# A change to a kernel

A Trainium2 kernel in Tile for eight cores. Each change is traced through the code before it is run; then its result is given, and at the end why.

## The inputs

From the reference program:

~~~python
kernel_name = 'mk_seq_preln_d1_jaxref_r8_1265df'
~~~

The reference program's inputs, by name, type and shape, before any split over the cores:

~~~text
L0_attn_normalized_resid_pre: bfloat16 [16, 512, 128]
L0_attn_Qs: bfloat16 [16, 128, 64]
L0_attn_Qbs: bfloat16 [16, 64]
L0_attn_Ks: bfloat16 [16, 128, 64]
L0_attn_Kbs: bfloat16 [16, 64]
L0_attn_Vs: bfloat16 [16, 128, 64]
L0_attn_Vbs: bfloat16 [16, 64]
L0_attn_O: bfloat16 [16, 64, 128]
L0_attn_Ob: bfloat16 [128]
L0_ffn_w_gate: bfloat16 [352, 128]
L0_ffn_w_up: bfloat16 [352, 128]
L0_ffn_w_down: bfloat16 [128, 352]
~~~

## The kernel

This version passes the check below.

~~~python
import contextlib
import concourse.bass as bass
from concourse import mybir
from concourse.masks import make_identity
ALU = mybir.AluOpType
ACTF = mybir.ActivationFunctionType
X = mybir.AxisListType.X
BF = mybir.dt.bfloat16
F32 = mybir.dt.float32
F16 = mybir.dt.float16
FR = mybir.dt.float32r
I32 = mybir.dt.int32
H, D, K = 16, 128, 64
NB, S = 2, 512
I = 352
TWO22 = float(2 ** 22)
def input_shard_spec():
    return {"L0_attn_normalized_resid_pre": (("core_a", "core_b", "hbm"), None, None)}
def kernel(tc, ins, outs):
    nc = tc.nc
    x = ins["L0_attn_normalized_resid_pre"]
    Wq, Wk, Wv, O = (ins["L0_attn_" + n] for n in ("Qs", "Ks", "Vs", "O"))
    bq, bk, bv, ob = (ins["L0_attn_" + n] for n in ("Qbs", "Kbs", "Vbs", "Ob"))
    wg, wu, wd = (ins["L0_ffn_" + n] for n in ("w_gate", "w_up", "w_down"))
    out = outs[0]
    with contextlib.ExitStack() as es:
        cst = es.enter_context(tc.tile_pool(name="cst", bufs=1))
        wk1 = es.enter_context(tc.tile_pool(name="wk1", bufs=1))
        wk2 = es.enter_context(tc.tile_pool(name="wk2", bufs=2))
        psS = es.enter_context(tc.tile_pool(name="psS", bufs=2, space=bass.MemoryType.PSUM))
        psZ = es.enter_context(tc.tile_pool(name="psZ", bufs=2, space=bass.MemoryType.PSUM))
        psM = es.enter_context(tc.tile_pool(name="psM", bufs=2, space=bass.MemoryType.PSUM))
        x_sb = cst.tile([128, NB, 4, D], BF, name="x_sb")
        wq_sb = wk1.tile([128, H, K], BF, name="wq_sb")
        wk_sb = wk1.tile([128, H, K], BF, name="wk_sb", tag="wk_sb")
        wv_sb = wk1.tile([128, H, K], BF, name="wv_sb", tag="wv_sb")
        o_sb = cst.tile([128, 8, D], BF, name="o_sb")
        nc.sync.dma_start(out=x_sb[:, 0], in_=x[0].rearrange("(t p) d -> p t d", p=128))
        bqk_sb = cst.tile([24, D], BF, name="bqk_sb")
        for g in range(2):
            hs = slice(8 * g, 8 * g + 8)
            nc.scalar.dma_start(out=wq_sb[:, hs], in_=Wq[hs].rearrange("h d k -> d h k"))
            nc.sync.dma_start(out=wk_sb[:, hs], in_=Wk[hs].rearrange("h d k -> d h k"))
        for j, t in enumerate((bq, bk, bv)):
            nc.scalar.dma_start(out=bqk_sb[8 * j:8 * j + 8, :], in_=t[:, :].rearrange("(a h) k -> a (h k)", h=2))
        for g in range(2):
            hs = slice(8 * g, 8 * g + 8)
            nc.sync.dma_start(out=wv_sb[:, hs], in_=Wv[hs].rearrange("h d k -> d h k"))
        nc.sync.dma_start(out=x_sb[:, 1], in_=x[1].rearrange("(t p) d -> p t d", p=128))
        nc.scalar.dma_start(out=o_sb[:], in_=O[:, :, :].rearrange("(a h) k d -> (h k) a d", h=2))
        ob_sb = cst.tile([128, D], BF, name="ob_sb")
        nc.sync.dma_start(out=ob_sb[:], in_=ob[:].unsqueeze(0).to_broadcast([128, D]))
        wf = cst.tile([128, 1120], BF, name="wf")
        nc.vector.memset(wf[:, 0:768], 0.0)
        for j, w in ((0, wg), (1, wu)):
            nc.sync.dma_start(out=wf[:, 384 * j:384 * j + 256].rearrange("p (t d) -> p t d", t=2),
                              in_=w[0:256, :].rearrange("(t p) d -> p t d", p=128))
            nc.scalar.dma_start(out=wf[0:96, 384 * j + 256:384 * j + 384], in_=w[256:352, :])
        nc.sync.dma_start(out=wf[:, 768:1120], in_=wd[:, :])
        ident = cst.tile([128, 128], BF, name="ident")
        make_identity(nc, ident[:])
        identr = cst.tile([128, 128], FR, name="identr")
        nc.vector.tensor_copy(identr[:], ident[:])
        identh = cst.tile([128, 128], F16, name="identh")
        nc.gpsimd.tensor_copy(identh[:], ident[:])
        mhalf = cst.tile([128, 8], F32, name="mhalf")
        nc.gpsimd.memset(mhalf[:], -0.5)
        maskT = cst.tile([128, 4, 128], BF, name="maskT")
        nc.gpsimd.memset(maskT[:], 0.0)
        nc.gpsimd.affine_select(out=maskT[:], in_=maskT[:], compare_op=ALU.is_ge, fill=-1e30, base=0,
                                pattern=[[0, 4], [1, 128]], channel_multiplier=-1)
        vaug = cst.tile([128, NB * 4, H, 66], FR, name="vaug")
        ones = cst.tile([128, 256], BF, name="ones")
        nc.vector.memset(ones[:], 1.0)
        nc.gpsimd.tensor_copy(vaug[:, :, :, K:66].rearrange("p t h k -> p (t h) k"),
                              ones[:].rearrange("p (a k) -> p a k", k=2))
        def ln_stats(srcs, tag):
            n = len(srcs)
            st = wk2.tile([128, n, 6], F32, name="st" + tag, tag="st" + tag)
            mv = wk2.tile([128, n, 2], F32, name="mv" + tag, tag="mv" + tag)
            for i, s in enumerate(srcs):
                nc.vector.bn_stats(st[:, i], s)
            for i in range(n):
                nc.vector.bn_aggr(mv[:, i], st[:, i])
            ve = wk2.tile([128, n], F32, name="ve" + tag, tag="ve" + tag)
            nc.vector.tensor_scalar(ve[:], mv[:, :, 1], 1e-5, None, op0=ALU.add)
            rs = wk2.tile([128, n], F32, name="rs" + tag, tag="rs" + tag)
            nc.gpsimd.tensor_tensor(rs[:], ve[:], mhalf[:, 0:n], op=ALU.pow)
            return mv, rs
        xnT = cst.tile([128, NB, S], FR, name="xnT")
        def ln1(b):
            mv, rs = ln_stats([x_sb[:, b, t] for t in range(4)], "a")
            xn = wk1.tile([128, 4, D], FR, name="xn", tag="xn")
            for t in range(4):
                nc.vector.tensor_scalar(xn[:, t], x_sb[:, b, t], mv[:, t, 0:1], rs[:, t:t + 1],
                                        op0=ALU.subtract, op1=ALU.mult)
            pT = psM.tile([128, 4, 128], FR, name="pT", tag="m")
            for t in range(4):
                nc.tensor.transpose(pT[:, t], xn[:, t], identr[:])
            nc.scalar.copy(xnT[:, b].rearrange("p (t q) -> p t q", t=4), pT[:])
        wqr = cst.tile([128, H, K], FR, name="wqr")
        wkr = cst.tile([128, H, K], FR, name="wkr")
        wvr = cst.tile([128, H, K], FR, name="wvr")
        orr = cst.tile([128, 8, D], FR, name="orr")
        qTs = cst.tile([128, NB, 8, S], FR, name="qTs")
        kTs = cst.tile([128, NB, 8, S], FR, name="kTs")
        bqkT = cst.tile([128, 24], F32, name="bqkT")
        def qkproj(b, hp):
            for dst, w, o in ((qTs, wqr, 0), (kTs, wkr, 8)):
                pp = psM.tile([128, 512], F32, name="pp", tag="m")
                nc.tensor.matmul(pp[:], lhsT=w[:, 2 * hp:2 * hp + 2].rearrange("p h k -> p (h k)"), rhs=xnT[:, b],
                                 start=True, stop=True)
                if o == 0:
                    nc.vector.tensor_scalar(dst[:, b, hp], pp[:], bqkT[:, o + hp:o + hp + 1], None, op0=ALU.add)
                else:
                    nc.scalar.activation(dst[:, b, hp], pp[:], ACTF.Identity, bias=bqkT[:, o + hp:o + hp + 1])
        def vproj(b, t):
            for c in range(2):
                pv = psM.tile([128, 512], F32, name="pv", tag="m")
                nc.tensor.matmul(pv[:], lhsT=xnT[:, b, t * 128:(t + 1) * 128],
                                 rhs=wvr[:, 8 * c:8 * c + 8].rearrange("p h k -> p (h k)"), start=True, stop=True)
                dst = vaug[:, b * 4 + t, 8 * c:8 * c + 8, 0:K]
                if c == 0:
                    nc.vector.tensor_copy(dst, pv[:].rearrange("p (h k) -> p h k", k=K))
                else:
                    nc.scalar.copy(dst, pv[:].rearrange("p (h k) -> p h k", k=K))
        def pairs_per_slot(qb):
            return {0: 4, 1: 2, 2: 1, 3: 1}[qb]
        def slot_scores(b, qb, hps):
            W = (qb + 1) * 128
            n = len(hps)
            ps = psS.tile([128, 2, 512], F32, name="ps", tag="s")
            for i, hp in enumerate(hps):
                for kb in range(qb + 1):
                    o = i * W + kb * 128
                    for par in range(2):
                        pr = slice(64 * par, 64 * par + 64)
                        nc.tensor.matmul(ps[:, par, o:o + 128], lhsT=kTs[pr, b, hp, kb * 128:kb * 128 + 128],
                                         rhs=qTs[pr, b, hp, qb * 128:qb * 128 + 128],
                                         start=(i == 0 and kb == 0), stop=False, skip_group_check=True)
            for par in range(2):
                dst = ps[:, par, 0:n * W].rearrange("p (n w) -> p n w", n=n)[:, :, qb * 128:qb * 128 + 128]
                nc.tensor.matmul(dst, lhsT=ident[:], rhs=maskT[:, 0:n], start=False, stop=True, skip_group_check=True)
            P = wk2.tile([128, 2, 512], FR, name="P", tag="P")
            nc.scalar.activation(P[:, :, 0:n * W], ps[:, :, 0:n * W], ACTF.Exp, scale=0.125)
            return P
        zcur = {}
        rl_all = cst.tile([128, NB * 4, H], F32, name="rl_all")
        def slot_av(b, qb, hps, P, post):
            W = (qb + 1) * 128
            for i, hp in enumerate(hps):
                g, gi = divmod(hp, 3)
                npair = 3 if g < 2 else 2
                if gi == 0:
                    zcur[0] = psZ.tile([128, 6, 66], F32, name="pz", tag="z")
                pz = zcur[0]
                for par in range(2):
                    for kb in range(qb + 1):
                        o = i * W + kb * 128
                        nc.tensor.matmul(pz[:, gi * 2 + par], lhsT=P[:, par, o:o + 128],
                                         rhs=vaug[:, b * 4 + kb, 2 * hp + par], start=(kb == 0), stop=(kb == qb))
                if gi == npair - 1:
                    nh = 2 * npair
                    rl = rl_all[:, b * 4 + qb, 6 * g:6 * g + nh]
                    nc.vector.reciprocal(rl, pz[:, 0:nh, 64])
                    zn = wk2.tile([128, 6, K], FR, name="zn", tag="zn")
                    nc.vector.tensor_tensor(zn[:, 0:nh], pz[:, 0:nh, 0:K], rl.unsqueeze(2).to_broadcast([128, nh, K]),
                                            op=ALU.mult)
                    post(g, npair, zn)
        x2 = cst.tile([128, NB, 4, D], F32, name="x2")
        ybf = cst.tile([128, 8, D], BF, name="ybf")
        def make_post(b, qb, q):
            zT = wk2.tile([128, 8, 128], FR, name="zT", tag="zT")
            def post(g, npair, zn):
                def f():
                    pT = psM.tile([128, 3, 128], FR, name="pTz", tag="m")
                    for j in range(npair):
                        nc.tensor.transpose(pT[:, j], zn[:, 2 * j:2 * j + 2].rearrange("p h k -> p (h k)"), identr[:])
                    nc.scalar.copy(zT[:, 3 * g:3 * g + npair], pT[:, 0:npair])
                q.append(f)
                if g == 2:
                    def o():
                        po = psM.tile([128, 128], F32, name="po", tag="m")
                        for hp in range(8):
                            nc.tensor.matmul(po[:], lhsT=zT[:, hp], rhs=orr[:, hp], start=(hp == 0), stop=(hp == 7))
                        nc.vector.tensor_tensor(x2[:, b, qb], po[:], x2[:, b, qb], op=ALU.add)
                    q.append(o)
            return post
        def quant_steps(src, ncol, dst, tag, tie=1.0):
            nb = ncol // 16
            v = {}
            r3 = lambda ap: ap.rearrange("p (n j) -> p n j", j=16)
            def s1():
                am = wk2.tile([128, nb], F32, name="am" + tag, tag="am" + tag)
                nc.vector.tensor_reduce(am[:], r3(src), axis=X, op=ALU.max, apply_absolute_value=True)
                s22 = wk2.tile([128, nb], F32, name="s22" + tag, tag="s22" + tag)
                nc.vector.tensor_scalar(s22[:], am[:], 2.0 ** -22 / 6.0 / tie, 1e-12 * 2.0 ** -22, op0=ALU.mult, op1=ALU.max)
                iv = wk2.tile([128, nb], F32, name="iv" + tag, tag="iv" + tag)
                nc.vector.reciprocal(iv[:], s22[:])
                v["ns"] = wk2.tile([128, nb], F32, name="ns" + tag, tag="ns" + tag)
                nc.vector.tensor_scalar(v["ns"][:], am[:], -1.0 / 6.0, -1e-12, op0=ALU.mult, op1=ALU.min)
                v["Y"] = wk1.tile([128, ncol], F32, name="Y" + tag, tag="Y" + tag)
                nc.gpsimd.tensor_tensor(r3(v["Y"][:]), r3(src), iv[:].unsqueeze(2).to_broadcast([128, nb, 16]), op=ALU.mult)
            def s2():
                Y = v["Y"]
                y = wk1.tile([128, ncol], F32, name="y" + tag, tag="y" + tag)
                nc.scalar.mul(y[:], Y[:], 2.0 ** -22)
                nc.vector.tensor_scalar(Y[:].bitcast(I32), Y[:].bitcast(I32), 0x7FFFFFFF, None, op0=ALU.bitwise_and)
                nc.vector.scalar_tensor_tensor(y[:], Y[:], TWO22 + 2.0, y[:], op0=ALU.max, op1=ALU.add)
                r = wk1.tile([128, ncol], BF, name="r" + tag, tag="r" + tag)
                nc.vector.scalar_tensor_tensor(r[:], Y[:], TWO22 + 2.0, y[:], op0=ALU.max, op1=ALU.subtract)
                nc.gpsimd.tensor_tensor(r3(dst), r3(r[:]), v["ns"][:].unsqueeze(2).to_broadcast([128, nb, 16]), op=ALU.mult)
            return [s1, s2]
        wgT = cst.tile([128, 384], F16, name="wgT")
        wuT = cst.tile([128, 384], F16, name="wuT")
        wdT = cst.tile([128, 3, 128], F16, name="wdT")
        wfq = wk1.tile([128, 1120], F16, name="wfq", tag="wk_sb")
        def wprep_steps():
            def tr(j, dst):
                def f():
                    pw = psM.tile([128, 3, 128], F16, name="pw", tag="m")
                    for t in range(3):
                        n = 128 if (t < 2 or j < 2) else 96
                        nc.tensor.transpose(pw[0:n, t], wfq[:, 384 * j + 128 * t:384 * j + 128 * t + n], identh[:])
                    if j < 2:
                        nc.vector.tensor_copy(dst[:].rearrange("p (t q) -> p t q", t=3), pw[:])
                    else:
                        nc.vector.tensor_copy(dst[:, 0:2], pw[:, 0:2])
                        nc.vector.tensor_copy(dst[0:96, 2], pw[0:96, 2])
                return f
            out = []
            for c in range(2):
                sl = slice(560 * c, 560 * c + 560)
                out += quant_steps(wf[:, sl], 560, wfq[:, sl], "h", tie=1.0 - 2.0 ** -19)
            return out + [tr(0, wgT), tr(1, wuT), tr(2, wdT)]
        evs = [cst.tile([128, 8, n, D], BF, name="ev%d" % i) for i, n in enumerate((2, 2, 2, 1, 1))]
        def ffn_steps(u, blks, cc):
            n = len(blks)
            v = {}
            steps = []
            def f1():
                v["ln"] = ln_stats([x2[:, b, t] for b, t in blks], "f")
            def f2():
                mv, rs = v["ln"]
                for i, (b, t) in enumerate(blks):
                    nc.vector.tensor_scalar(xn2[:, i], x2[:, b, t], mv[:, i, 0:1], rs[:, i:i + 1],
                                            op0=ALU.subtract, op1=ALU.mult)
            xn2 = wk2.tile([128, n, D], F32, name="xn2", tag="xn2")
            xq = wk2.tile([128, n, D], F16, name="xq", tag="xq")
            steps += [f1, f2]
            steps += quant_steps(xn2[:].rearrange("p t d -> p (t d)"), n * D, xq[:].rearrange("p t d -> p (t d)"), "x")
            xqT = wk2.tile([128, n, 128], F16, name="xqT", tag="xqT")
            def f3():
                pT = psM.tile([128, n, 128], F16, name="pTx", tag="m")
                for i in range(n):
                    nc.tensor.transpose(pT[:, i], xq[:, i], identh[:])
                nc.scalar.copy(xqT[:], pT[:])
            steps.append(f3)
            h = wk1.tile([128, n, I], F32, name="h", tag="h")
            def f4(i):
                def f():
                    pg = psM.tile([128, 512], F32, name="pg", tag="m")
                    nc.tensor.matmul(pg[:, 0:I], lhsT=xqT[:, i], rhs=wgT[:, 0:I], start=True, stop=True)
                    pu = psM.tile([128, 512], F32, name="pu", tag="m")
                    nc.tensor.matmul(pu[:, 0:I], lhsT=xqT[:, i], rhs=wuT[:, 0:I], start=True, stop=True)
                    th = wk2.tile([128, I], F32, name="th", tag="th")
                    nc.scalar.activation(th[:], pg[:, 0:I], ACTF.Tanh, scale=0.5)
                    nc.vector.scalar_tensor_tensor(th[:], th[:], 1.0, pg[:, 0:I], op0=ALU.add, op1=ALU.mult)
                    nc.vector.scalar_tensor_tensor(h[:, i], th[:], 0.5, pu[:, 0:I], op0=ALU.mult, op1=ALU.mult)
                return f
            steps += [f4(i) for i in range(n)]
            hq = wk1.tile([128, n, I], F16, name="hq", tag="hq")
            steps += quant_steps(h[:].rearrange("p t i -> p (t i)"), n * I, hq[:].rearrange("p t i -> p (t i)"), "h")
            def f5(i):
                def f():
                    pT = psM.tile([128, 3, 128], F16, name="pTh", tag="m")
                    for c in range(3):
                        m = 128 if c < 2 else 96
                        nc.tensor.transpose(pT[0:m, c], hq[:, i, c * 128:c * 128 + m], identh[:])
                    hqT = wk2.tile([128, 3, 128], F16, name="hqT", tag="hqT")
                    nc.vector.tensor_copy(hqT[:, 0:2], pT[:, 0:2])
                    nc.vector.tensor_copy(hqT[0:96, 2], pT[0:96, 2])
                    v["hqT"] = hqT
                return f
            def f6(i):
                b, t = blks[i]
                def f():
                    hqT = v["hqT"]
                    po = psM.tile([128, 128], F32, name="pd", tag="m")
                    for c in range(3):
                        m = 128 if c < 2 else 96
                        nc.tensor.matmul(po[:], lhsT=hqT[0:m, c], rhs=wdT[0:m, c], start=(c == 0), stop=(c == 2))
                    nc.vector.tensor_tensor(ybf[:, base + i], po[:], x2[:, b, t], op=ALU.add)
                return f
            base = (0, 2, 4, 6, 7)[u]
            for i in range(n):
                steps += [f5(i), f6(i)]
            def f7():
                ev = evs[u]
                cc.remote_dma_broadcast_einops(ev[:].rearrange("p r t d -> p r (t d)"),
                                               ybf[:, base:base + n].rearrange("p t d -> p (t d)"),
                                               remote_sem=cc.sems[u], repeat="R p f -> S p R f")
                cc.wait_inc(cc.sems[u], 16, acquire=[ev[:]])
                for i, (b, t) in enumerate(blks):
                    eng = (nc.sync, nc.scalar)[i] if u == 4 else nc.sync
                    eng.dma_start(out=out[:, t * 128:t * 128 + 128, :].rearrange("(r b) p d -> b p r d", b=2)[b],
                                  in_=ev[:, :, i])
            steps.append(f7)
            return steps
        ln1(0)
        for g in range(2):
            hs = slice(8 * g, 8 * g + 8)
            nc.vector.tensor_copy(wqr[:, hs], wq_sb[:, hs])
            nc.gpsimd.tensor_copy(wkr[:, hs], wk_sb[:, hs])
        psb = psM.tile([128, 24], BF, name="psb", tag="m")
        nc.tensor.transpose(psb[:], bqk_sb[:], ident[0:24, 0:24])
        nc.vector.tensor_copy(bqkT[:], psb[:])
        nc.vector.tensor_copy(wvr[:, 0:8], wv_sb[:, 0:8])
        nc.gpsimd.tensor_copy(wvr[:, 8:16], wv_sb[:, 8:16])
        for hp in range(8):
            qkproj(0, hp)
            if hp == 3:
                ln1(1)
        vproj(0, 0)
        nc.gpsimd.tensor_copy(orr[:], o_sb[:])
        def cvec_step():
            pt = psM.tile([128, 128], F32, name="pt", tag="m")
            bvT = wk1.tile([128, 8, 128], BF, name="bvT", tag="wv_sb")
            nc.vector.tensor_copy(bvT[:], bqkT[:, 16:24].unsqueeze(2).to_broadcast([128, 8, 128]))
            for j in range(8):
                nc.tensor.matmul(pt[:], lhsT=bvT[:, j], rhs=o_sb[:, j], start=(j == 0), stop=(j == 7))
            cvec = cst.tile([128, D], F32, name="cvec")
            nc.vector.tensor_tensor(cvec[:], pt[:], ob_sb[:], op=ALU.add)
            nc.gpsimd.tensor_tensor(x2[:].rearrange("p b t d -> p (b t) d"), x_sb[:].rearrange("p b t d -> p (b t) d"),
                                    cvec[:].unsqueeze(1).to_broadcast([128, NB * 4, D]), op=ALU.add)
        blocks = [(0, 0), (0, 1), (1, 0), (1, 1), (0, 2), (1, 2), (0, 3), (1, 3)]
        with tc.collective(replica_groups=[list(range(8))], shared_outs=[e[:] for e in evs], sems=5) as cc:
            qa, qb_, qf = [], [], []
            qa += [lambda: vproj(0, 1), cvec_step]
            qa += [(lambda hp=hp: qkproj(1, hp)) for hp in range(8)]
            qa += [(lambda t=t: vproj(1, t)) for t in range(2)]
            qa += [lambda: vproj(0, 2), lambda: vproj(1, 2), lambda: vproj(0, 3), lambda: vproj(1, 3)]
            wp = wprep_steps()
            pend = []
            ffn_after = {1: (0, [(0, 0), (0, 1)]), 3: (1, [(1, 0), (1, 1)]), 5: (2, [(0, 2), (1, 2)]),
                         6: (3, [(0, 3)]), 7: (4, [(1, 3)])}
            need_a = {2: 12, 4: 16}
            na = len(qa)
            def run(q, k):
                for _ in range(min(k, len(q))):
                    q.pop(0)()
            prev = None
            for bi, (b, qb) in enumerate(blocks):
                if bi == 2:
                    run(qa, max(0, 12 - (na - len(qa))))
                if bi == 4:
                    run(qa, len(qa))
                post = make_post(b, qb, qb_)
                npp = pairs_per_slot(qb)
                for s in range(0, 8, npp):
                    hps = list(range(s, s + npp))
                    P = slot_scores(b, qb, hps)
                    if prev is not None:
                        slot_av(*prev)
                    prev = (b, qb, hps, P, post)
                    run(qa, 2 if bi < 2 else 1)
                    run(qb_, 1)
                    if bi >= 1:
                        run(wp, 1)
                    run(qf, 2)
                if bi - 1 in ffn_after:
                    pass
                slot_av(*prev)
                prev = None
                run(qb_, len(qb_))
                if bi in ffn_after:
                    u, blks = ffn_after[bi]
                    if u == 0:
                        run(wp, len(wp))
                    qf += ffn_steps(u, blks, cc)
            run(qf, len(qf))
~~~

## The check

Each version is built for the chip and then run in the instruction-level simulator with its race detector on. The run must end, and the outputs must be finite and agree with the reference within bounds. A version can fail by a data race, a semaphore race, a deadlock, NaN or inf, wrong values, a read of memory that it has not written, or a refusal by the build. The simulator fills memory that was never written with NaN and refuses most reads of bytes that still belong to an earlier tile. Tile gives a tile its slot at its first write; tiles of one tag take their slots in the order in which the code first writes them, while other ready work may be reordered; a deadlock over slots is found when the kernel is built.

## Change 1, to the kernel above

~~~diff
--- before.py
+++ after.py
@@ -35,28 +35,32 @@
         wk_sb = wk1.tile([128, H, K], BF, name="wk_sb", tag="wk_sb")
         wv_sb = wk1.tile([128, H, K], BF, name="wv_sb", tag="wv_sb")
         o_sb = cst.tile([128, 8, D], BF, name="o_sb")
+        ms = es.enter_context(tc.manual_schedule())
+        warm = cst.tile([128, 512], BF, name="warm")
+        nc.vector.memset(warm[:], 0.5)
+        bqk_sb = cst.tile([24, D], BF, name="bqk_sb")
+        ob_sb = cst.tile([128, D], BF, name="ob_sb")
+        wf = cst.tile([128, 1120], BF, name="wf")
+        nc.vector.memset(wf[:, 0:768], 0.0)
         nc.sync.dma_start(out=x_sb[:, 0], in_=x[0].rearrange("(t p) d -> p t d", p=128))
-        bqk_sb = cst.tile([24, D], BF, name="bqk_sb")
-        for g in range(2):
-            hs = slice(8 * g, 8 * g + 8)
-            nc.scalar.dma_start(out=wq_sb[:, hs], in_=Wq[hs].rearrange("h d k -> d h k"))
-            nc.sync.dma_start(out=wk_sb[:, hs], in_=Wk[hs].rearrange("h d k -> d h k"))
+        nc.scalar.dma_start(out=wq_sb[:], in_=Wq[:, :, :].rearrange("h d k -> d h k"))
+        nc.sync.dma_start(out=wk_sb[:], in_=Wk[:, :, :].rearrange("h d k -> d h k"))
         for j, t in enumerate((bq, bk, bv)):
             nc.scalar.dma_start(out=bqk_sb[8 * j:8 * j + 8, :], in_=t[:, :].rearrange("(a h) k -> a (h k)", h=2))
-        for g in range(2):
-            hs = slice(8 * g, 8 * g + 8)
-            nc.sync.dma_start(out=wv_sb[:, hs], in_=Wv[hs].rearrange("h d k -> d h k"))
+        nc.sync.dma_start(out=wv_sb[:], in_=Wv[:, :, :].rearrange("h d k -> d h k"))
         nc.sync.dma_start(out=x_sb[:, 1], in_=x[1].rearrange("(t p) d -> p t d", p=128))
-        nc.scalar.dma_start(out=o_sb[:], in_=O[:, :, :].rearrange("(a h) k d -> (h k) a d", h=2))
-        ob_sb = cst.tile([128, D], BF, name="ob_sb")
+        nc.sync.dma_start(out=o_sb[:], in_=O[:, :, :].rearrange("(a h) k d -> (h k) a d", h=2))
         nc.sync.dma_start(out=ob_sb[:], in_=ob[:].unsqueeze(0).to_broadcast([128, D]))
-        wf = cst.tile([128, 1120], BF, name="wf")
-        nc.vector.memset(wf[:, 0:768], 0.0)
         for j, w in ((0, wg), (1, wu)):
             nc.sync.dma_start(out=wf[:, 384 * j:384 * j + 256].rearrange("p (t d) -> p t d", t=2),
                               in_=w[0:256, :].rearrange("(t p) d -> p t d", p=128))
-            nc.scalar.dma_start(out=wf[0:96, 384 * j + 256:384 * j + 384], in_=w[256:352, :])
+            nc.sync.dma_start(out=wf[0:96, 384 * j + 256:384 * j + 384], in_=w[256:352, :])
         nc.sync.dma_start(out=wf[:, 768:1120], in_=wd[:, :])
+        dumy = cst.tile([128, 8], F32, name="dumy")
+        nc.scalar.activation(dumy[:], warm[:, 0:8], ACTF.Exp)
+        pw0 = psS.tile([128, 2, 512], F32, name="pw0", tag="s")
+        for i in range(12):
+            nc.tensor.matmul(pw0[:, i % 2], lhsT=warm[:, 0:128], rhs=warm[:], start=True, stop=True)
         ident = cst.tile([128, 128], BF, name="ident")
         make_identity(nc, ident[:])
         identr = cst.tile([128, 128], FR, name="identr")
@@ -72,8 +76,6 @@
         vaug = cst.tile([128, NB * 4, H, 66], FR, name="vaug")
         ones = cst.tile([128, 256], BF, name="ones")
         nc.vector.memset(ones[:], 1.0)
-        nc.gpsimd.tensor_copy(vaug[:, :, :, K:66].rearrange("p t h k -> p (t h) k"),
-                              ones[:].rearrange("p (a k) -> p a k", k=2))
         def ln_stats(srcs, tag):
             n = len(srcs)
             st = wk2.tile([128, n, 6], F32, name="st" + tag, tag="st" + tag)
@@ -88,12 +90,18 @@
             nc.gpsimd.tensor_tensor(rs[:], ve[:], mhalf[:, 0:n], op=ALU.pow)
             return mv, rs
         xnT = cst.tile([128, NB, S], FR, name="xnT")
-        def ln1(b):
-            mv, rs = ln_stats([x_sb[:, b, t] for t in range(4)], "a")
+        xns = {}
+        def ln1a(b):
+            xns[b] = ln_stats([x_sb[:, b, t] for t in range(4)], "a")
+        def ln1b(b):
+            mv, rs = xns[b]
             xn = wk1.tile([128, 4, D], FR, name="xn", tag="xn")
             for t in range(4):
                 nc.vector.tensor_scalar(xn[:, t], x_sb[:, b, t], mv[:, t, 0:1], rs[:, t:t + 1],
                                         op0=ALU.subtract, op1=ALU.mult)
+            xns[b] = xn
+        def ln1c(b):
+            xn = xns[b]
             pT = psM.tile([128, 4, 128], FR, name="pT", tag="m")
             for t in range(4):
                 nc.tensor.transpose(pT[:, t], xn[:, t], identr[:])
@@ -105,15 +113,18 @@
         qTs = cst.tile([128, NB, 8, S], FR, name="qTs")
         kTs = cst.tile([128, NB, 8, S], FR, name="kTs")
         bqkT = cst.tile([128, 24], F32, name="bqkT")
-        def qkproj(b, hp):
-            for dst, w, o in ((qTs, wqr, 0), (kTs, wkr, 8)):
-                pp = psM.tile([128, 512], F32, name="pp", tag="m")
-                nc.tensor.matmul(pp[:], lhsT=w[:, 2 * hp:2 * hp + 2].rearrange("p h k -> p (h k)"), rhs=xnT[:, b],
+        def qkproj(b, hp, big=False):
+            if big:
+                p2 = psS.tile([128, 2, 512], F32, name="p2", tag="s")
+                pq, pk = p2[:, 0], p2[:, 1]
+            else:
+                pq = psM.tile([128, 512], F32, name="pq", tag="m")[:]
+                pk = psM.tile([128, 512], F32, name="pk", tag="m")[:]
+            for pp, w in ((pq, wqr), (pk, wkr)):
+                nc.tensor.matmul(pp, lhsT=w[:, 2 * hp:2 * hp + 2].rearrange("p h k -> p (h k)"), rhs=xnT[:, b],
                                  start=True, stop=True)
-                if o == 0:
-                    nc.vector.tensor_scalar(dst[:, b, hp], pp[:], bqkT[:, o + hp:o + hp + 1], None, op0=ALU.add)
-                else:
-                    nc.scalar.activation(dst[:, b, hp], pp[:], ACTF.Identity, bias=bqkT[:, o + hp:o + hp + 1])
+            nc.vector.tensor_scalar(qTs[:, b, hp], pq, bqkT[:, hp:hp + 1], None, op0=ALU.add)
+            nc.scalar.activation(kTs[:, b, hp], pk, ACTF.Identity, bias=bqkT[:, 8 + hp:9 + hp])
         def vproj(b, t):
             for c in range(2):
                 pv = psM.tile([128, 512], F32, name="pv", tag="m")
@@ -126,7 +137,7 @@
                     nc.scalar.copy(dst, pv[:].rearrange("p (h k) -> p h k", k=K))
         def pairs_per_slot(qb):
             return {0: 4, 1: 2, 2: 1, 3: 1}[qb]
-        def slot_scores(b, qb, hps):
+        def scores_mm(b, qb, hps):
             W = (qb + 1) * 128
             n = len(hps)
             ps = psS.tile([128, 2, 512], F32, name="ps", tag="s")
@@ -141,6 +152,10 @@
             for par in range(2):
                 dst = ps[:, par, 0:n * W].rearrange("p (n w) -> p n w", n=n)[:, :, qb * 128:qb * 128 + 128]
                 nc.tensor.matmul(dst, lhsT=ident[:], rhs=maskT[:, 0:n], start=False, stop=True, skip_group_check=True)
+            return ps
+        def scores_exp(ps, qb, hps):
+            W = (qb + 1) * 128
+            n = len(hps)
             P = wk2.tile([128, 2, 512], FR, name="P", tag="P")
             nc.scalar.activation(P[:, :, 0:n * W], ps[:, :, 0:n * W], ACTF.Exp, scale=0.125)
             return P
@@ -307,22 +322,24 @@
                                   in_=ev[:, :, i])
             steps.append(f7)
             return steps
-        ln1(0)
-        for g in range(2):
-            hs = slice(8 * g, 8 * g + 8)
-            nc.vector.tensor_copy(wqr[:, hs], wq_sb[:, hs])
-            nc.gpsimd.tensor_copy(wkr[:, hs], wk_sb[:, hs])
+        ln1a(0)
+        nc.scalar.copy(wqr[:, 0:8], wq_sb[:, 0:8])
+        nc.scalar.copy(wqr[:, 8:16], wq_sb[:, 8:16])
+        ln1b(0)
         psb = psM.tile([128, 24], BF, name="psb", tag="m")
         nc.tensor.transpose(psb[:], bqk_sb[:], ident[0:24, 0:24])
+        nc.vector.tensor_copy(wkr[:, 0:8], wk_sb[:, 0:8])
         nc.vector.tensor_copy(bqkT[:], psb[:])
-        nc.vector.tensor_copy(wvr[:, 0:8], wv_sb[:, 0:8])
+        ln1c(0)
+        nc.gpsimd.tensor_copy(wkr[:, 8:16], wk_sb[:, 8:16])
         nc.gpsimd.tensor_copy(wvr[:, 8:16], wv_sb[:, 8:16])
+        nc.gpsimd.tensor_copy(wvr[:, 0:8], wv_sb[:, 0:8])
+        nc.gpsimd.tensor_copy(vaug[:, :, :, K:66].rearrange("p t h k -> p (t h) k"),
+                              ones[:].rearrange("p (a k) -> p a k", k=2))
+        nc.gpsimd.tensor_copy(orr[:], o_sb[:])
         for hp in range(8):
-            qkproj(0, hp)
-            if hp == 3:
-                ln1(1)
+            qkproj(0, hp, big=True)
         vproj(0, 0)
-        nc.gpsimd.tensor_copy(orr[:], o_sb[:])
         def cvec_step():
             pt = psM.tile([128, 128], F32, name="pt", tag="m")
             bvT = wk1.tile([128, 8, 128], BF, name="bvT", tag="wv_sb")
@@ -333,49 +350,72 @@
             nc.vector.tensor_tensor(cvec[:], pt[:], ob_sb[:], op=ALU.add)
             nc.gpsimd.tensor_tensor(x2[:].rearrange("p b t d -> p (b t) d"), x_sb[:].rearrange("p b t d -> p (b t) d"),
                                     cvec[:].unsqueeze(1).to_broadcast([128, NB * 4, D]), op=ALU.add)
-        blocks = [(0, 0), (0, 1), (1, 0), (1, 1), (0, 2), (1, 2), (0, 3), (1, 3)]
+        blocks = [(0, 0), (0, 1), (0, 2), (1, 0), (1, 1), (1, 2), (0, 3), (1, 3)]
+        units = {1: (0, [(0, 0), (0, 1)]), 3: (1, [(0, 2), (1, 0)]), 5: (2, [(1, 1), (1, 2)]),
+                 6: (3, [(0, 3)]), 7: (4, [(1, 3)])}
         with tc.collective(replica_groups=[list(range(8))], shared_outs=[e[:] for e in evs], sems=5) as cc:
-            qa, qb_, qf = [], [], []
-            qa += [lambda: vproj(0, 1), cvec_step]
-            qa += [(lambda hp=hp: qkproj(1, hp)) for hp in range(8)]
-            qa += [(lambda t=t: vproj(1, t)) for t in range(2)]
-            qa += [lambda: vproj(0, 2), lambda: vproj(1, 2), lambda: vproj(0, 3), lambda: vproj(1, 3)]
-            wp = wprep_steps()
-            pend = []
-            ffn_after = {1: (0, [(0, 0), (0, 1)]), 3: (1, [(1, 0), (1, 1)]), 5: (2, [(0, 2), (1, 2)]),
-                         6: (3, [(0, 3)]), 7: (4, [(1, 3)])}
-            need_a = {2: 12, 4: 16}
-            na = len(qa)
-            def run(q, k):
-                for _ in range(min(k, len(q))):
-                    q.pop(0)()
-            prev = None
+            zq = []
+            chA = [lambda: vproj(0, 1), lambda: ln1a(1), lambda: vproj(0, 2), lambda: ln1b(1), cvec_step, lambda: ln1c(1)]
+            chA += [(lambda hp=hp: qkproj(1, hp)) for hp in range(8)]
+            chA += [(lambda t=t: vproj(1, t)) for t in range(3)] + [lambda: vproj(0, 3), lambda: vproj(1, 3)]
+            chW = wprep_steps()
+            chF = []
+            slots = []
             for bi, (b, qb) in enumerate(blocks):
-                if bi == 2:
-                    run(qa, max(0, 12 - (na - len(qa))))
-                if bi == 4:
-                    run(qa, len(qa))
-                post = make_post(b, qb, qb_)
                 npp = pairs_per_slot(qb)
-                for s in range(0, 8, npp):
-                    hps = list(range(s, s + npp))
-                    P = slot_scores(b, qb, hps)
-                    if prev is not None:
-                        slot_av(*prev)
-                    prev = (b, qb, hps, P, post)
-                    run(qa, 2 if bi < 2 else 1)
-                    run(qb_, 1)
-                    if bi >= 1:
-                        run(wp, 1)
-                    run(qf, 2)
-                if bi - 1 in ffn_after:
-                    pass
-                slot_av(*prev)
-                prev = None
-                run(qb_, len(qb_))
-                if bi in ffn_after:
-                    u, blks = ffn_after[bi]
-                    if u == 0:
-                        run(wp, len(wp))
-                    qf += ffn_steps(u, blks, cc)
-            run(qf, len(qf))
+                for s0 in range(0, 8, npp):
+                    slots.append((bi, b, qb, list(range(s0, s0 + npp)), s0 + npp == 8))
+            posts = [make_post(b, qb, zq) for b, qb in blocks[:0]]
+            post_of = {}
+            done_ln1 = [False]
+            def fill(k):
+                for _ in range(k):
+                    progressed = False
+                    for ch in [chA, chW] + chF:
+                        if ch:
+                            ch.pop(0)()
+                            progressed = True
+                    if not progressed:
+                        break
+            def ensure_a(left):
+                while len(chA) > left:
+                    chA.pop(0)()
+            def after_block(bi):
+                if bi in units:
+                    u, blks = units[bi]
+                    chF.append(ffn_steps(u, blks, cc))
+            ns = len(slots)
+            PS = {}
+            PS[0] = scores_mm(*slots[0][1:4])
+            prevP = None
+            for s in range(ns + 1):
+                if s + 1 < ns:
+                    nbi, nb, nqb, nh, _ = slots[s + 1]
+                    if nbi == 1 and slots[s][0] == 0:
+                        pass
+                    if nbi == 3 and slots[s][0] == 2:
+                        ensure_a(5)
+                    PS[s + 1] = scores_mm(nb, nqb, nh)
+                if s < ns:
+                    P = scores_exp(PS.pop(s), slots[s][2], slots[s][3])
+                if s >= 1:
+                    bi, b, qb, hps, last = slots[s - 1]
+                    if bi not in post_of:
+                        post_of[bi] = make_post(b, qb, zq)
+                        need = {0: 99, 1: 18, 2: 16, 3: 4, 4: 3, 5: 2, 6: 1, 7: 0}[bi]
+                        ensure_a(need)
+                    slot_av(b, qb, hps, prevP, post_of[bi])
+                if s < ns:
+                    prevP = P
+                if zq:
+                    zq.pop(0)()
+                if s >= 1 and last:
+                    while zq:
+                        zq.pop(0)()
+                    after_block(bi)
+                    if bi == 1:
+                        while chW:
+                            chW.pop(0)()
+                fill(1)
+            while any(chF):
+                fill(1)
~~~

### Trace

1. The diff, hunk by hunk.
 - Load hunk: enters `tc.manual_schedule()`; adds `warm`, `dumy` and `pw0` (tag "s", psS); merges the half-weight DMAs; moves several DMAs to the sync queue.
 - `vaug` ones copy: moved later.
 - `ln1`: split into `ln1a`, `ln1b`, `ln1c`, which pass values through `xns`.
 - `qkproj`: may take a two-bank `p2` of tag "s" instead of two tiles of tag "m".
 - `slot_scores`: split into `scores_mm` and `scores_exp`.
 - Preamble: weight casts redistributed over scalar, vector and gpsimd; `ln1(1)` leaves the preamble.
 - Main loop: rewritten around `slots`, `chA`, `chW`, `chF`, `zq`; new block order; new FFN units.

2. Warm-up operands. `nc.vector.memset(warm[:], 0.5)` writes all 512 columns before the activation and the twelve matmuls read them. Each matmul writes `pw0[:, i % 2]`, 512 fp32, which is one 2 KiB bank, with `start=True`. The Trainium skill, on the PSUM page, gives one matmul output at most one bank, and this fits. PSUM total: psS 2×2, psZ 2, psM 2, eight banks. No excess there.

3. Does the larger `qkproj` lock tag "s"? The order is `pw0`, then eight `p2`, then the `ps` tiles. `p2` for hp 1 needs `pw0`'s slot, which the PE's earlier warm-up matmuls alone use. `p2` for hp 2 needs the readers of hp 1's predecessor: the vector add into `qTs` and the scalar activation into `kTs`. Both are written before the next matmul, so nothing waits on something later in its own queue. The slot chain advances.

4. Preamble producers. `wqr` comes from scalar copies. `wkr[:, 0:8]` is cast on vector and 8:16 on gpsimd. `bqkT` follows the `psb` transpose, which uses `ident`. `ln1c(0)` writes `xnT[:, 0]` before `qkproj(0, 0)`. `wvr`, the `vaug` ones and `orr` are all written before `vproj(0, 0)`. Is `wk_sb` free for `wfq`, which shares its tag? Its last readers are the `wkr` casts, traced before any `chW` step. Likewise `wv_sb` is read only by the two gpsimd casts ahead of `bvT`. Each name has a writer.

5. Contents of `chA`, by index: 0 `vproj(0,1)`, 1 `ln1a(1)`, 2 `vproj(0,2)`, 3 `ln1b(1)`, 4 `cvec_step`, 5 `ln1c(1)`, 6–13 `qkproj(1,0..7)`, 14–16 `vproj(1,0..2)`, 17 `vproj(0,3)`, 18 `vproj(1,3)`. The length is 19.

6. Do the `need` counts cover the values? Block 1: 18 left, index 0 gone, `vproj(0,1)` present. Block 2: 16 left, index 2 gone. Block 3: 4 left, index 14 gone. Blocks 4 and 5: 3 and 2 left, indices 15 and 16 gone. Block 6: 1 left, index 17 gone. Block 7: 0. For scores, `if nbi == 3 and slots[s][0] == 2: ensure_a(5)` forces indices 0–13, so every `qkproj(1, hp)` precedes its scores. Values, queries and keys are covered. The counts say nothing yet of `x2`.

7. Who writes `x2`? Only `cvec_step` fills it: `nc.gpsimd.tensor_tensor(x2[:]..., x_sb..., cvec..., op=ALU.add)`. The other writer, `o()`, is a read-modify-write: `nc.vector.tensor_tensor(x2[:, b, qb], po[:], x2[:, b, qb], op=ALU.add)`. So `cvec_step` must be traced before the first `o()`. Is it?

8. First trips. Block 0 is (0,0) with four pairs per slot, so slots 0 and 1. Block 1 has slots 2–5, block 2 slots 6–13.
 - s=0: scores for slot 1, exp for slot 0, no `slot_av`; `zq` empty; `fill(1)` pops index 0.
 - s=1: scores for slot 2; block 0's post is made; `need` is 99, so `ensure_a` pops nothing. `slot_av` on hp 0..3 completes g=0 and queues one `f`; `zq.pop(0)()` runs it. `last` is False. `fill(1)` pops index 1.
 - s=2: `slots[1]` has hp 4..7 and `last` True. `bi` is 0 and already in `post_of`, so no `ensure_a`. hp 5 queues `f` for g=1; hp 7 queues `f` for g=2 and then `o`. One pop runs g=1; then `while zq: zq.pop(0)()` runs g=2 and `o()`.
 At that point `chA` has lost indices 0 and 1 only. Index 4 is still queued.

9. Could anything else have run `cvec_step`? The preamble only defines it. `chW` holds the weight steps, and `ensure_a(5)` fires only at the block 2 to 3 boundary. The pops after s=2 are index 2 at s=2's end, index 3 at s=3, index 4 at s=4. Block 1's `ensure_a(18)` finds 17 or fewer left and does nothing. Hence `o()` for (0,0) is traced two trips before `x2` has any data. The passing code ran two `qa` items after its first scores, so `cvec_step` came out in block 0's first slot, ahead of any `o`; that order is lost here.

10. Consequence. No dependency can make the earlier-traced `o()` wait for the later write; the tracker instead orders the later gpsimd write behind it. `x2[:, 0, 0]` is read as 128 columns of never-written SBUF. `x2` is a bufs=1 tile of its own tag in `cst`, so no valid content precedes it. The sum is non-finite under the NaN fill. `cvec_step` later overwrites it with x plus `cvec`, so even without that detection the attention term of (0,0) would be missing from the output.

11. Remaining places. Unit 0 has 14 steps, at s=6..19, and unit 1 starts at s=16; unit 0's `h` is last read near s=13, before unit 1's `f4`, so the single-buffer tags do not cross. Unit 3 with 11 steps runs s=36..46 and unit 4 starts at s=44, again clear. The `last` variable is read only for s>=1, after assignment. The eight `evs` slices follow `base`, with matching sizes 2, 2, 2, 1, 1.

12. Weighing. The read of `x2[:, 0, 0]` before `cvec_step` is certain on every schedule, occurs early, and precedes the wrong values it would leave behind. It should be met as a read of memory never written; the nearest alternative label is the NaN that the fill yields in the same instruction. No slot cycle or illegal operand was found ahead of it. The forecast is a failure by an unwritten read.

Verdict before the run: it reads memory that it has not written, or goes out of bounds (chance of passing: 3 in 100).

### Result

The version read memory that it had not written, or went out of bounds.

~~~text
concourse.bass_interp.WorkerFailure: Worker process crashed during simulation: 1 (exit code 1), 2 (exit code 1), 3 (exit code 1), 4 (exit code 1), 5 (exit code 1), 6 (exit code 1), 7 (exit code 1), 8 (exit code 1)
Worker 1 raised RuntimeError: Attempt to read data for sbuf tensor x2_183 (id: 32) accessed memory that's uninitialized
(The other workers' errors are in this exception's `raised`, and on stderr.)
~~~

## Trying a fix

Steps 8 to 10 found this fault: the message's uninitialized sbuf tensor `x2_183` (id: 32) is `x2`, read by block 0's `o()`. `cvec_step` sits at index 4 of `chA`; it has to be at index 0 or 1. Index 1 keeps `vproj(0, 2)` at 2, which `need` assumes.

~~~diff
--- before.py
+++ after.py
@@ -356,5 +356,5 @@
         with tc.collective(replica_groups=[list(range(8))], shared_outs=[e[:] for e in evs], sems=5) as cc:
             zq = []
-            chA = [lambda: vproj(0, 1), lambda: ln1a(1), lambda: vproj(0, 2), lambda: ln1b(1), cvec_step, lambda: ln1c(1)]
+            chA = [lambda: vproj(0, 1), cvec_step, lambda: vproj(0, 2), lambda: ln1a(1), lambda: ln1b(1), lambda: ln1c(1)]
             chA += [(lambda hp=hp: qkproj(1, hp)) for hp in range(8)]
             chA += [(lambda t=t: vproj(1, t)) for t in range(3)] + [lambda: vproj(0, 3), lambda: vproj(1, 3)]
~~~

`cvec_step` now comes out at the end of s=1, before the first `o()` at s=2, so all of `x2` has data. The length stays 19, both `vproj` indices hold, and `ln1a`, `ln1b`, `ln1c` keep their order ahead of `qkproj(1, 0)`. No tile is added, and the `bvT` slot depends only on earlier casts. The remaining risk is a fault in the later blocks that the early stop hid; the slot and unit order shows none. Chance of passing: 86 in 100.

The patched version passed the check.

The run confirms that with `cvec_step` at index 1 the read of unwritten `x2` is gone and nothing it hid fails the check; the patched version was not run on a chip. The patch cures the order and gives up no part of the change. "it has to be at index 0 or 1" is false: `need` 14 for block 0 would force the old index 4 at s=1. As patched, the order rests on the pace of `fill(1)`, since `need` for block 0 stays 99.

## Why change 1 failed

For most reads, the vector add's of `x2` here among them, a tile must have data before an instruction reads it; the rule comes from the message, and the order of the read and the write comes from the code. Before the change, `run(qa, 2 if bi < 2 else 1)` ran `cvec_step` in block 0's first slot.

On a chip. `o()` would add to leftover bytes, and the later `cvec_step` would overwrite `x2`, so (0,0) would lose its attention term before unit 0 reads it at s=6.

The trace in hindsight. The forecast of the trace was right. Steps 8 and 9 decided it, and both recount correctly.

Step 11 has two false counts, neither bearing on the fault. "The eight `evs` slices" should be five tiles, of sizes 2, 2, 2, 1, 1; eight is the block count of `ybf`. "runs s=36..46" should end the loop at s=44, because `range(ns + 1)` with 44 slots stops there; nine of unit 3's 11 steps run in the loop and two in the closing `while any(chF)`.

Step 12 weighed a NaN against the unwritten read; the result shows the read is refused first.

To carry over. When initialisation of an accumulator is moved into a queue of deferred steps, count the queue's pops up to the first step that reads and adds to it, and check whether a forcing count covers that initialiser or only the pace of the pops does.
